# A change to a kernel

A Trainium2 kernel in Tile. Each change is traced through the code before it is run; then its result is given, and at the end why.

## The inputs

From the reference program:

~~~python
kernel_name = 'mk_conv_preact_d2_conv_nchw48_42d280'
~~~

The reference program's inputs, by name, type and shape:

~~~text
x: float32 [1, 48, 256, 256]
L0_conv_w_qkv: float32 [144, 48]
L0_conv_w_dw: float32 [144, 1, 3, 3]
L0_conv_temperature: float32 [8, 1, 1]
L0_conv_w_proj: float32 [48, 48]
L1_conv_Ws: float32 [3, 64, 64]
L1_conv_Hs: float32 [3, 64, 64]
L1_conv_Cs: float32 [3, 48, 48]
~~~

## The kernel

This version passes the check below. Parts that the changes do not touch are left out, as marked.

~~~python
import math
from contextlib import ExitStack
import concourse.bass as bass
import concourse.tile as tile
from concourse import mybir
from concourse._compat import with_exitstack
from concourse.masks import make_identity
F32 = mybir.dt.float32
F32R = mybir.dt.float32r
AF = mybir.ActivationFunctionType
ALU = mybir.AluOpType
AX = mybir.AxisListType
PSUM = bass.MemoryType.PSUM
DRAM = bass.MemoryType.DRAM
C = 48
H = W = 256
HALF = H // 2
P2 = 2 * C
SP3 = 4
PF = 128
KS = 4
KK = KS * KS
NH = 8
HD = C * KK // NH
NT = (H // KS) * (W // KS)
NBORDER = (H // KS + 2) * (W // KS + 2) - NT
EPS = 1e-5
TMAX = 60.0
CH = 7
CR = 9
HC = 3 * C // NH
NP1 = CH * HC
NZ = NP1 // 3
PX = W // KS
H0 = 2
M0 = H0 * HC
M1 = (NH - H0) * HC
GROUPS = [(0, H0), (H0, NH)]
NOT = 2
SR = 4
# ... lines 41 to 46 stand in the diff
    tc: tile.TileContext,
    x: bass.AP,
    w_qkvT: bass.AP,
    w_dw: bass.AP,
    temp: bass.AP,
    w_projT: bass.AP,
# ... lines 53 to 59 left out
):
    nc = tc.nc
    xc = x.rearrange("b c y x -> (b c) y x")
    oc = out.rearrange("b c y x -> (b c) y x")
    const = ctx.enter_context(tc.tile_pool(name="const", bufs=1))
    dram = ctx.enter_context(tc.tile_pool(name="dram", bufs=1, space=DRAM))
# ... lines 66 to 72 stand in the diff
    make_identity(nc, ident)
    plain = const.tile([128, 2], F32, name="plain")
    nc.vector.memset(plain[:, 0:1], 0.0)
    nc.vector.memset(plain[:, 1:2], 1.0)
    ones = const.tile([1, 1], F32, name="ones")
    nc.vector.memset(ones, 1.0)
    tb = const.tile([1, NH], F32, name="tb")
    nc.gpsimd.dma_start(out=tb, in_=temp.rearrange("h a b -> (a b) h"))
    rows_of = [[slice(s * 64 + k, (s + 1) * 64, SP3) for k in range(3)] for s in range(2)]
    plain = const.tile([128, 2], F32, name="plain")
    nc.vector.memset(plain[:, 0:1], 0.0)
    nc.vector.memset(plain[:, 1:2], 1.0)
    gm = const.tile([PF, PF], F32, name="gm")
    wq = const.tile([PF, 64], F32, name="wq")
    nc.vector.memset(wq, 0.0)
# ... lines 88 to 96 stand in the diff
        twice = ini.tile([C, 64 + C], F32, name="twice")
        nc.vector.memset(twice, 0.0)
        w48 = ini.tile([C, 3 * C], F32, name="w48")
        nc.gpsimd.dma_start(out=w48, in_=w_qkvT)
        g48 = ini.tile([C, C], F32, name="g48")
        nc.gpsimd.dma_start(out=g48, in_=gmat[0:C, 0:C])
        p48 = ini.tile([C, C], F32, name="p48")
        nc.gpsimd.dma_start(out=p48, in_=w_projT)
        unit = ident[:C, :C].rearrange("c (i k) -> c i k", k=3)
        for s in range(2):
# ... lines 107 to 109 left out
            nc.vector.tensor_copy(twice[:, s * 64 : s * 64 + C], ident[:C, :C])
        nc.vector.tensor_add(spread, one_half[:, 0], one_half[:, 1])
        def through(lhsT, rhs, more=()):
            ps = ips.tile([128, 512], F32, name="ips")
            ps = ps[: lhsT.shape[1], : rhs.shape[1]]
            pairs = [(lhsT, rhs), *more]
            for i, (a, b) in enumerate(pairs):
                nc.tensor.matmul(ps, lhsT=a, rhs=b, start=(i == 0), stop=(i + 1 == len(pairs)))
            return ps
        def by_head(w, h0, h1):
            return w.rearrange("p (z h e) -> p z h e", z=3, h=NH)[:, :, h0:h1]
        def mixed(w, n):
            return w[:, : n * HC].rearrange("p (h z e) -> p z h e", h=n, z=3)
        ps = through(spread, w48)
        nc.vector.tensor_copy(mixed(wq, H0), by_head(ps, 0, H0))
        ps = through(twice, w48)
        nc.vector.tensor_copy(mixed(wr, NH - H0), by_head(ps, H0, NH))
        nc.vector.tensor_copy(fold, through(one_half[:, 0], twice))
        gs = ini.tile([C, PF], F32, name="gs")
        nc.vector.tensor_copy(gs, through(g48, spread))
        nc.vector.tensor_copy(gm, through(spread, gs))
        wt = ini.tile([C, 2, P2], F32, name="wt")
        nc.vector.memset(wt, 0.0)
        ps = ips.tile([128, 512], F32, name="ips")
        nc.tensor.transpose(ps[:C, :C], p48, ident[:C, :C])
# ... lines 135 to 140 stand in the diff
            src = plain[:, int(value) : int(value) + 1].rearrange("p (u v) -> p u v", u=1)
            eng.copy(t, src.to_broadcast([128, a, b]))
# ... lines 143 to 156 stand in the diff
    rstd0 = const.tile([PF, 1], F32, name="rstd0")
# ... lines 158 to 167 stand in the diff
        pm = pspool.tile([PF, 1], F32, name="pm", tag="pstat")
        nc.tensor.matmul(pm, lhsT=gm, rhs=mv[:, 0:1], start=True, stop=True)
        behind()
        nc.vector.tensor_copy(mean, pm)
        d = pool.tile([PF, 1], F32, name="gsd")
        nc.vector.tensor_sub(d, mv[:, 0:1], mean)
        e = pool.tile([PF, 1], F32, name="gse")
        nc.vector.scalar_tensor_tensor(e, d, d, mv[:, 1:2], ALU.mult, ALU.add)
        pv = pspool.tile([PF, 1], F32, name="pv", tag="pstat")
        nc.tensor.matmul(pv, lhsT=gm, rhs=e, start=True, stop=True)
        behind()
# ... lines 179 to 181 left out
        nc.scalar.activation(g, f, AF.Sqrt)
        nc.vector.reciprocal(rstd, g)
    def both_halves(t, y, n):
        return [t[:, s * HALF + y : s * HALF + y + n, :] for s in range(2)]
    def begin(to, rows, engs, into=True):
        for k in range(3):
            for s in range(2):
                a, b = (to[rows_of[s][k]], rows[s][k::3])
                engs[s % len(engs)].dma_start(out=a if into else b, in_=b if into else a)
    order = [(3, 0), (3, 1), (2, 0), (2, 1), (1, 1), (1, 0), (0, 1), (0, 0)]
    def both_parts(t, k, y, n):
        yw, i = order[k]
        y += yw * WS + i * TP // PX * KS
        return [t[:, y + s * (WS // 2) : y + s * (WS // 2) + n, :] for s in range(2)]
    class Strip:
        def __init__(self, j):
            self.j = j
        def load(self):
            self.xs = cv.tile([64 + C, SR, W], F32, name="xs", bufs=2)
            for s, rows in enumerate(both_halves(xc, SR * self.j, SR)):
                nc.sync.dma_start(out=self.xs[s * 64 : s * 64 + C], in_=rows)
        def run(self, pool):
            self.ot = ots[self.j % len(ots)]
            for i in range(0, SR, 2):
                ps = pool.tile([128, 2, 512], F32, name="big")
                for s in range(2):
                    r = slice(s * 64, s * 64 + C)
                    nc.tensor.matmul(
                        ps[:M1, s, :],
# ... lines 211 to 215 left out
                nc.scalar.activation(
                    self.ot[:, :, i : i + 2, 1 : W + 1],
                    ps[:M1].rearrange("p s (a b) -> p s a b", a=2),
                    AF.Identity,
                    bias=bias[:M1, 1:2],
                )
        def store(self):
# ... lines 223 to 255 stand in the diff
                self.acc,
                self.pad[:, dy : dy + KS, dx : dx + W],
                dwt[:, self.h, tap : tap + 1],
                self.acc,
                ALU.mult,
# ... lines 261 to 267 stand in the diff
            nc.vector.tensor_reduce(self.ss, self.sq.rearrange("p a (x b) -> p x a b", b=KS), AX.XY, ALU.add)
# ... lines 269 to 284 stand in the diff
            z = self.pool.tile([NP1, PX], F32, name="z", bufs=self.bufs)
            nc.vector.tensor_mul(z, y, y)
            nc.vector.tensor_mul(z, z, n)
            nc.vector.scalar_tensor_tensor(z, z, -10.0 / 3.0, z, ALU.add, ALU.mult)
            nc.vector.scalar_tensor_tensor(y, z, 5.0, y, ALU.add, ALU.mult)
            nc.vector.tensor_mul(z, y, y)
            nc.vector.scalar_tensor_tensor(z, z, -0.5 * 0.375**2, n, ALU.mult, ALU.mult)
            nc.vector.scalar_tensor_tensor(y, z, 1.5, y, ALU.add, ALU.mult)
            nc.vector.tensor_scalar(y, y, nmul3[:, self.h : self.h + 1], nadd, ALU.mult, ALU.add)
            self.y = y
        def scale(self):
            acc = self.acc.rearrange("p a (x b) -> p a x b", b=KS)
            y = self.y.rearrange("p (u x v) -> p u x v", u=1, v=1).to_broadcast([NP1, KS, PX, KS])
            nc.vector.tensor_tensor(acc, acc, y, ALU.mult)
        def patches(self):
            self.o = self.pool.tile([NP1, KK, PX], F32, name="o", bufs=self.bufs)
            nc.scalar.copy(
                self.o.rearrange("p (a b) x -> p a b x", a=KS), self.acc.rearrange("p a (x b) -> p a b x", b=KS)
            )
        def high(self):
            self.oh = self.pool.tile([NP1, KK, PX], F32R, name="oh", bufs=self.bufs)
            nc.scalar.copy(self.oh, self.o)
        def low(self, eng=nc.vector):
            self.ol = self.pool.tile([NP1, KK, PX], F32R, name="ol", tag="t4", bufs=self.bufs)
            eng.tensor_sub(self.ol, self.o, self.oh.bitcast(F32))
        def store(self, parts=(0, 1, 2), eng=nc.gpsimd):
            px = slice(self.r * PX, (self.r + 1) * PX)
            for i in parts:
                p = slice(2 * NZ, NP1) if i == 2 else slice(0, 2 * NZ)
                eng.dma_start(
                    out=qkv[self.h][i].rearrange("z j (c k) n -> (z j c) k n", k=KK)[p, :, px],
                    in_=(self.o if i == 2 else (self.ol if i else self.oh).bitcast(F32))[p],
                )
# ... lines 318 to 346 stand in the diff
                nc.tensor.matmul(
                    ps[:, i, :],
                    lhsT=qt[:, r, q0 : q0 + 128],
                    rhs=kts[2 * j + i][:, r // 2, :],
                    start=(r == 0),
                    stop=(r == 2),
                )
    def depthwise_all(h):
        rows = [Depthwise(h, r) for r in range(CR + 1)]
        rows[0].load()
        for i, d in enumerate(rows):
            if i < CR:
                rows[i + 1].load()
            d.first()
            for t in range(1, 9):
# ... lines 362 to 408 stand in the diff
            for y in (0, H + 1):
                nc.gpsimd.dma_start(out=t[:, y, :], in_=zr[: (h1 - h0) * HC])
        xr = xnp.tile([PF, HALF, W], F32, name="xr")
        parts = [8, 24, 32, 32, 16, 8, 4, 4]
        st0 = cst.tile([PF, HALF * W // 512, 6], F32, name="st0")
        for i, LR in enumerate(parts):
            j = sum(parts[:i])
            fill(xr[:, j : j + LR, :], nc.vector if i in (0, 2) else nc.scalar)
            begin(xr[:, j : j + LR, :], both_halves(xc, j, LR), (nc.sync, nc.scalar))
        for j in range(0, HALF, 16):
            for i in range(0, 16, 2):
                nc.vector.bn_stats(st0[:, (j + i) // 2, :], xr[:, j + i : j + i + 2, :].rearrange("p a b -> p (a b)"))
        group_stats(st0, mean0, rstd0, cst, nps)
        for g, w in enumerate((wq, wr)):
            if g:
                both = cst.tile([64 + C, 2], F32, name="both")
                pf = nps.tile([64 + C, 2], F32, name="pf", tag="pstat")
# ... lines 426 to 429 left out
            m = w.shape[1]
            pb = nps.tile([128, 1], F32, name="pb0", tag="pstat")
            if g:
                nc.tensor.matmul(pb[:m], lhsT=w[:C], rhs=both[:C, 0:1], start=True, stop=True)
            for o in (0, 64) if g == 0 else ():
# ... lines 435 to 483 stand in the diff
                        y = c * QR + n * OR + i
                        nc.tensor.matmul(
                            ps[c * 64 : (c + 1) * 64, s, :],
                            lhsT=wq[r],
                            rhs=xr[r, y : y + 2, :].rearrange("p a b -> p (a b)"),
                            start=True,
# ... lines 490 to 496 stand in the diff
            for c in range(2):
# ... lines 498 to 503 stand in the diff
    NX = 3
    one = attention.enter_context(tc.tile_pool(name="one", bufs=2, space=PSUM))
    ots = [cv.tile([M1, 2, SR, W + 2], F32, name=f"ot{i}") for i in range(NOT)]
    def edges():
        for t in ots:
            nc.gpsimd.memset(t[:, :, :, 0:1], 0.0)
            nc.gpsimd.memset(t[:, :, :, W + 1 : W + 2], 0.0)
    with tc.If(nc.values_load(large) > 0):
        edges()
        with tc.tile_pool(name="sps", bufs=2, space=PSUM) as sps:
            for j in range(HALF // SR):
                w = Strip(j)
# ... lines 516 to 522 stand in the diff
        ) as mps:
            for h in range(NH):
                kts = []
                for m in range(NM):
                    kt = mk.tile([128, 2, 512], F32R, name="mkt")
                    load_keys(kt, h, m)
                    kts.append(kt)
                for nb in range(NB):
# ... lines 531 to 534 left out
                    for j in range(4):
                        ps = mps.tile([128, 2, 512], F32, name="mps")
                        logits(ps, qt, kts, nb % 2 * 128, j)
                        cut = mq.tile([128, 1024], F32, name="cut")
                        nc.vector.tensor_scalar(
                            cut, ps.rearrange("p a b -> p (a b)"), 1.0, 0.0, ALU.mult, ALU.max, accum_out=mx[:, j : j + 1]
                        )
# ... lines 542 to 549 stand in the diff
        NK = 4
        NS = 3
        LOADS = (1, 2, 4, 5, 7, 8)
        RP = TP // PX * KS
        NG = NB // G
        keys, queries, values, oaccs = {}, {}, {}, {}
        def load_key(h, m, eng=nc.sync):
            keys[h, m] = ah.tile([128, 2, 512], F32R, name="kt", bufs=14)
            load_keys(keys[h, m], h, m, eng)
        def load_query(h, g):
            queries[h, g] = ah.tile([128, 3, 256], F32R, name="qt", bufs=2)
# ... lines 561 to 567 stand in the diff
            for i in range(4):
                nc.tensor.transpose(ps[:, i, :], values[h, m][:, i * 128 : (i + 1) * 128], ident[:HD, :HD])
            vT = ah.tile([128, 4, HD], F32, name="vT", bufs=8)
            nc.scalar.copy(vT, ps)
            values[h, m] = vT
        border = ao.tile([128, 1], F32, name="border")
        nc.vector.memset(border, math.log(NBORDER))
        def scores(h, *nbs, behind=None):
            blocks = []
            for nb in nbs:
# ... lines 578 to 581 left out
                blocks.append((h, nb, e, zs))
            kts = [keys[h, m] for m in range(NM)]
            for j in range(4):
                for h, nb, e, zs in blocks:
                    b = h * NB + nb
                    ps = big.tile([128, 2, 512], F32, name="big")
                    logits(ps, queries[h, nb // 2], kts, nb % 2 * 128, j)
                    nc.scalar.activation(
                        e[:, j * 1024 : (j + 1) * 1024],
                        ps.rearrange("p a b -> p (a b)"),
# ... lines 592 to 595 left out
                if j == 0 and behind:
                    behind()
            return blocks
        def normalised(h, nb, e, zs):
            zt = asm.tile([128, 1], F32, name="zt")
            nc.vector.tensor_reduce(zt, zs, AX.X, ALU.add)
            rz = asm.tile([128, 1], F32, name="rz")
            nc.vector.reciprocal(rz, zt)
            vn = asm.tile([128, HD], F32, name="vn")
            nc.vector.tensor_scalar_mul(vn, values[h, nb // 4][:, nb % 4, :], rz)
            return e, vn
        def parts_of(slot):
            q, j = divmod(slot, NS)
            return q * (NS + 1) + j, q * (NS + 1) + NS, j
        def weigh(h, g, blocks, pair):
            ps = big.tile([128, 2, 512], F32, name="big")
            for u in range(2):
                m, last, j = parts_of(2 * pair + u)
                for i, (e, vn) in enumerate(blocks):
                    for p in range(NS + 1):
                        c, n = (p, m) if p < NS else (j, last)
                        nc.tensor.matmul(
                            ps[p * 32 : (p + 1) * 32, u, :],
# ... lines 619 to 623 left out
            if g == 0:
                oaccs[h, pair] = ao.tile([128, 2, 512], F32, name="oacc", bufs=4)
                nc.vector.tensor_copy(oaccs[h, pair], ps)
                return
            old = oaccs[h, pair]
            if h == NH - 1 and g == NG - 1 and pair == 2:
                oaccs[h, pair] = pe.tile([128, 2, 512], F32, name="last")
            nc.vector.tensor_add(oaccs[h, pair], ps, old)
        def store(h, pair):
            T = 512 // TP
# ... lines 634 to 639 stand in the diff
                    eng.dma_start(
                        out=rows.rearrange("t c n -> c t n"),
                        in_=oaccs[h, pair][p0:p1, u, :].rearrange("c (t n) -> c t n", t=T),
                    )
        def load_pot0(ki, half, c0, c1, eng):
            w, i = order[0]
            src = os_[(w * 2 + i) * 2 + half].rearrange("(c k) n -> c k n", k=KK)
            r = half * C
            eng.dma_start(out=pot0[ki][r + c0 : r + c1], in_=src[c0:c1, ki * KS : (ki + 1) * KS, :])
# ... lines 649 to 654 left out
        strips = [Strip(j) for j in range(HALF // SR)]
        with tc.manual_schedule():
            load_query(0, 1)
            strips[0].load()
            block, other = scores(0, 0, 1)
            for h in range(NH):
                more = h + 1 < NH
                rows = {r: Depthwise(h + 1, r) for r in range(CR + 1)} if more else {}
                for g in range(NG):
                    p, d, n = rows.get(g - 2), rows.get(g - 1), rows.get(g)
                    if not more and g == 0:
                        convolution.close()
                        early = ExitStack()
                        pe = early.enter_context(tc.tile_pool(name="pe", bufs=1, side="right"))
                        xts = [pe.tile([PF, RP, W], F32, name=f"xt{t}") for t in range(NX)]
                        for t in xts:
                            nc.gpsimd.memset(t, 1.0)
                        pot0 = [ah.tile([128, 2, 512], F32R, name="kt", bufs=14) for _ in range(KS)]
# ... lines 673 to 675 left out
                    if more and CR + 2 <= g < CR + 6:
                        for m in range(2 if g < CR + 5 else 1):
                            load_value(h + 1, (g - CR - 2) * 2 + m)
                    if h > 0 and g == 1:
                        load_value(h, NM - 1)
                    if more and CR + 3 <= g < CR + 6:
                        for m in range(2):
                            load_key(h + 1, (g - CR - 3) * 2 + m)
                    blocks = [normalised(*block)]
                    if h or g:
                        (other,) = scores(h, g * G + 1, behind=p and p.norm)
                    if p:
                        p.root()
# ... lines 689 to 693 left out
                    elif more:
                        load_query(h + 1, g + 2 - NG)
                    if p:
                        p.scale()
                    if d:
                        for t in range(1, 4):
                            d.tap(t)
                    if g + 1 < NG:
                        (block,) = scores(h, (g + 1) * G)
                    elif more:
                        (block,) = scores(h + 1, 0)
                    blocks.append(normalised(*other))
                    if d:
                        for t in range(4, 9):
                            d.tap(t)
# ... lines 709 to 755 left out
        def project(k, pot, part, xt, new):
            R = xt.shape[1]
            PY = R // KS
            xv = xt.rearrange("p (py ki) x -> p ki py x", ki=KS)
            for ki in range(KS):
                ps = new(PY)
# ... lines 762 to 774 left out
        def in_big(n):
            ps = big.tile([128, 2, 512], F32, name="big")
# ... lines 777 to 783 left out
    HW = WS // 2
    PR = 8
    NPC = HW // PR
    CF = 64
    units = [(yw, xh) for yw in range(H // WS) for xh in range(2)]
# ... lines 789 to 791 left out
    def load_piece(yw, i, s, y, n, eng):
        y0 = yw * WS + s * HW + i * PR + y
        for k in range(3):
            eng.dma_start(out=piece(yw, i)[rows_of[s][k], y : y + n, :], in_=x1s[k::3, y0 : y0 + n, :])
    with tc.tile_pool(name="pjx", bufs=1) as pjx, tc.tile_pool(name="pj", bufs=1) as pj, tc.tile_pool(name="pjs", bufs=1) as pjs, tc.tile_pool(
        name="pps", bufs=3, space=PSUM
    ) as pps, tc.tile_pool(name="pp1", bufs=1, space=PSUM) as pp1:
# ... lines 799 to 811 left out
        at = pjs.tile([64, PF], F32, name="at")
# ... lines 813 to 819 left out
        for k, xus_k in enumerate(xus, 1):
            yw, i = order[k]
            ot = pots[k % 3]
# ... lines 823 to 841 left out
        with tc.manual_schedule(engines={mybir.EngineType.PE}):
# ... lines 843 to 856 left out
    with tc.tile_pool(name="lz", bufs=2) as lz, tc.tile_pool(name="lr", bufs=6) as lr, tc.tile_pool(name="ly", bufs=2) as ly, tc.tile_pool(name="ps1", bufs=2, space=PSUM) as ps1, tc.tile_pool(
        name="ps2", bufs=1, space=PSUM
    ) as ps2, tc.tile_pool(name="ps3", bufs=1, space=PSUM) as ps3:
# ... lines 860 to 895 left out
        def over_c(u):
# ... lines 897 to 899 left out
            for p in range(NPC):
                xq = piece(yw, p)
                for g, (y0, n) in enumerate(((0, 3), (3, 3), (6, 2))):
# ... lines 903 to 914 left out
                    to, src = zv[:, :, y : y + n, :], pa[:, :, : n * T3 * C].rearrange("p s (y k) -> p s y k", y=n)
                    copy = nc.scalar.copy if (p * 3 + g) % (4 if u else 2) == 1 else nc.vector.tensor_copy
# ... lines 917 to 953 left out
        def residual(u, q, pc):
# ... lines 955 to 957 left out
            rv = rt[:, :, cols].rearrange("p (s i) x -> p s i x", s=2)
# ... lines 959 to 966 left out
        with tc.manual_schedule():
# ... lines 968 to 973 left out
            late = None
            for u in range(NU):
                yw, xh = units[u]
                ahead = over_c(u + 1) if u + 1 < NU else iter(())
                for q in range(NQ):
# ... lines 979 to 989 left out
                    late = u, q
            over_h(*late)
def kernel(**inputs):
# ... lines 993 to 996 left out
    half = _np.arange(P2) // C
# ... lines 998 to 1017 left out
    for name, a in given:
        a = _np.ascontiguousarray(a)
        arrays[f"in_{name}_dram"] = a
        args.append(nc.dram_tensor(f"in_{name}_dram", a.shape, mybir.dt.from_np(a.dtype), kind="ExternalInput").ap())
    args.append(nc.dram_tensor("out_0_dram", (1, C, H, W), F32, kind="ExternalOutput").ap())
# ... lines 1023 to 1026 left out
~~~

## The check

Each version is built for the chip and then run in the instruction-level simulator with its race detector on. The run must end, and the outputs must be finite and agree with the reference within bounds. A version can fail by a data race, a semaphore race, a deadlock, NaN or inf, wrong values, a read of memory that it has not written, or a refusal by the build. The simulator fills memory that was never written with NaN and refuses most reads of bytes that still belong to an earlier tile. Tile gives a tile its slot at its first write; tiles of one tag take their slots in the order in which the code first writes them, while other ready work may be reordered; a deadlock over slots is found when the kernel is built.

## Change 1, to the kernel above

~~~diff
--- before.py
+++ after.py
@@ -41,6 +41,12 @@
 TP = 256
 T3 = 3
 WS = 64
+HE = HC // 3
+BR = 16
+BQ = 4
+QR = HALF // 2
+BI = (BR + 2) * HE
+BN = 4 * PX
 @with_exitstack
 def conv_preact_kernel(
     ctx: ExitStack,
@@ -66,7 +72,8 @@
     TR = 2 * CR * KS + (CH - 1) * CR * KS
     CN = CR * PX
     t1 = [dram.tile([(h1 - h0) * HC, TR, W + 2], F32, name=f"t1_{h0}") for h0, h1 in GROUPS]
-    qkv = [dram.tile([3, 3, CH, HD, CN + PX], F32, name=f"qkv{h}") for h in range(NH)]
+    qkv = [None] + [dram.tile([3, 3, CH, HD, CN + PX], F32, name=f"qkv{h}") for h in range(1, NH)]
+    qkv0 = dram.tile([3, 3, 4, HD, BQ, BN], F32, name="qkv0")
     os_ = dram.tile([NT // TP, C * KK, TP], F32, name="os_")
     x1s = dram.tile([C, H, W], F32, name="x1s")
     ident = const.tile([128, 128], F32, name="ident")
@@ -88,9 +95,17 @@
     wr = const.tile([64 + C, M1], F32, name="wr")
     wp = const.tile([P2, PF], F32, name="wp")
     spread = const.tile([C, PF], F32, name="spread")
+    same = const.tile([NP1, NP1], F32, name="same")
+    nmul = const.tile([NP1, NH], F32, name="nmul")
+    nadd = const.tile([NP1, 1], F32, name="nadd")
+    nmul3 = const.tile([NP1, NH], F32, name="nmul3")
     taps = ExitStack()
     early_only = taps.enter_context(tc.tile_pool(name="diag", bufs=1))
     fold = early_only.tile([PF, 64 + C], F32, name="fold")
+    band = early_only.tile([BI, 3, 3, HD], F32, name="band")
+    same4 = early_only.tile([HD, HD], F32, name="same4")
+    temp0 = early_only.tile([HD, 1], F32, name="temp0")
+    dws = w_dw.rearrange("(z h e) i a b -> z e h (i a b)", z=3, h=NH)
     with tc.tile_pool(name="ini", bufs=1, side="right") as ini, tc.tile_pool(name="ips", bufs=2, space=PSUM) as ips:
         one_half = ini.tile([C, 2, PF], F32, name="half")
         nc.vector.memset(one_half, 0.0)
@@ -135,6 +150,75 @@
         for s in range(2):
             nc.vector.tensor_copy(wt[:, s, s * C : (s + 1) * C], ps[:C, :C])
         nc.vector.tensor_copy(wp, through(wt[:, 0], one_half[:, 0], [(wt[:, 1], one_half[:, 1])]))
+        w27 = ini.tile([HE, 3, 9], F32, name="w27")
+        for z in range(3):
+            nc.gpsimd.dma_start(out=w27[:, z, :], in_=dws[z][:, 0, :])
+        pick6 = ini.tile([HE, BR + 2, HE], F32, name="pick6")
+        nc.vector.tensor_copy(
+            pick6, ident[:HE, :HE].rearrange("k (u c) -> k u c", u=1).to_broadcast([HE, BR + 2, HE])
+        )
+        dwk = ini.tile([BI, 3, 3, 3], F32, name="dwk")
+        nc.vector.tensor_copy(
+            dwk.rearrange("p z a b -> p (z a b)"),
+            through(pick6.rearrange("k y c -> k (y c)"), w27.rearrange("c z t -> c (z t)")),
+        )
+        moved = ini.tile([BI, 3, HD], F32, name="moved")
+        for dy in range(3):
+            nc.vector.tensor_copy(
+                moved[:, dy, :].rearrange("p (l c k) -> p l c k", l=4, c=HE),
+                ident[:BI, dy * HE : dy * HE + HD].rearrange("p (l k c) -> p l c k", l=4, c=HE),
+            )
+        for z in range(3):
+            for dx in range(3):
+                to = band[:, z, dx, :]
+                for dy in range(3):
+                    at = moved[:, dy, :]
+                    if dy == 0:
+                        nc.vector.tensor_scalar_mul(to, at, dwk[:, z, dy, dx : dx + 1])
+                    else:
+                        nc.vector.scalar_tensor_tensor(to, at, dwk[:, z, dy, dx : dx + 1], to, ALU.mult, ALU.add)
+        pick4 = ini.tile([4, 4, HD // 4], F32, name="pick4")
+        nc.vector.tensor_copy(
+            pick4, ident[:4, :4].rearrange("k (l u) -> k l u", u=1).to_broadcast([4, 4, HD // 4])
+        )
+        pick4 = pick4.rearrange("k l u -> k (l u)")
+        nc.vector.tensor_copy(same4, through(pick4, pick4))
+        tabs = const.tile([1, 2], F32, name="tabs")
+        nc.vector.tensor_reduce(tabs[:, 0:1], tb, AX.X, ALU.max)
+        nc.vector.tensor_reduce(tabs[:, 1:2], tb, AX.X, ALU.min, negate=True)
+        tlarge = const.tile([1, 1], F32, name="tlarge")
+        nc.vector.tensor_reduce(tlarge, tabs, AX.X, ALU.max)
+        large = const.tile([1, 1], mybir.dt.int32, name="large")
+        nc.vector.tensor_single_scalar(large, tlarge, TMAX, ALU.is_gt)
+        pick = ini.tile([2 * CH, NP1], F32, name="pick")
+        nc.vector.memset(pick, 0.0)
+        nc.vector.tensor_copy(
+            pick.rearrange("k (z j c) -> k z j c", j=CH, z=3)[:, 0:2],
+            ident[: 2 * CH, : 2 * CH]
+            .rearrange("k (z j u) -> k z j u", j=CH, u=1)
+            .to_broadcast([2 * CH, 2, CH, 6]),
+        )
+        pk = ips.tile([128, 512], F32, name="ips")[:NP1, :NP1]
+        nc.tensor.matmul(pk, lhsT=pick, rhs=pick, start=True, stop=True)
+        nc.vector.tensor_copy(same, pk)
+        row = ini.tile([1, NH + 1, NP1], F32, name="row")
+        rv = row.rearrange("u i (z j c) -> u i z j c", j=CH, z=3)
+        nc.vector.memset(row, 0.0)
+        for i in range(NH):
+            nc.vector.tensor_copy(
+                rv[:, i, 0], tb[:, i : i + 1].rearrange("u (j c) -> u j c", j=1).to_broadcast([1, CH, 6])
+            )
+        nc.vector.memset(rv[:, :NH, 1], 1.0)
+        nc.vector.memset(rv[:, NH, 2], 1.0)
+        pr = ips.tile([128, 512], F32, name="ips")[:NP1, : NH + 1]
+        for i in range(NH + 1):
+            nc.tensor.matmul(pr[:, i : i + 1], lhsT=row[:, i, :], rhs=ones, start=True, stop=True)
+        nc.vector.tensor_copy(nmul, pr[:, :NH])
+        nc.vector.tensor_copy(nadd, pr[:, NH : NH + 1])
+        nc.vector.tensor_scalar_mul(nmul3, nmul, 0.375)
+        one4 = ini.tile([1, HD], F32, name="one4")
+        nc.vector.memset(one4, 1.0)
+        nc.vector.tensor_copy(temp0, through(one4, tb[:, 0:1]))
     def fill(t, eng, value=0.0):
         if eng is nc.scalar:
             _, a, b = t.shape
@@ -143,14 +227,10 @@
         else:
             eng.memset(t, value)
     dwt = const.tile([NP1, NH, 9], F32, name="dwt")
-    dws = w_dw.rearrange("(z h e) i a b -> z e h (i a b)", z=3, h=NH)
     for z in range(3):
         for j in range(CH):
             p = (z * CH + j) * 6
             nc.gpsimd.dma_start(out=dwt[p : p + 6], in_=dws[z])
-    diag = early_only.tile([NP1, 9, NP1], F32, name="diag")
-    for t in range(9):
-        nc.gpsimd.tensor_scalar_mul(diag[:, t, :], ident[:NP1, :NP1], dwt[:, 0, t : t + 1])
     nmx = const.tile([128, NH * NT // 128], F32, name="nmx")
     nc.vector.memset(nmx, 0.0)
     mean0 = const.tile([PF, 1], F32, name="mean0")
@@ -158,10 +238,6 @@
     mean1 = const.tile([PF, 1], F32, name="mean1")
     rstd1 = const.tile([PF, 1], F32, name="rstd1")
     bias = const.tile([128, 2], F32, name="bias")
-    same = const.tile([NP1, NP1], F32, name="same")
-    nmul = const.tile([NP1, NH], F32, name="nmul")
-    nadd = const.tile([NP1, 1], F32, name="nadd")
-    nmul3 = const.tile([NP1, NH], F32, name="nmul3")
     def group_stats(st, mean, rstd, pool, pspool, behind=lambda: None):
         mv = pool.tile([PF, 2], F32, name="mv")
         nc.vector.bn_aggr(mv, st.rearrange("p n s -> p (n s)"))
@@ -223,33 +299,20 @@
             for s, rows in enumerate(both_halves(t1[1][:, 1:, :], SR * self.j, SR)):
                 nc.sync.dma_start(out=rows, in_=self.ot[:, s])
     class Depthwise:
-        def __init__(self, h, r, pool=None):
+        def __init__(self, h, r):
             self.h, self.r = h, r
-            self.pool, self.bufs = (pool, 4) if pool else (cv, 1)
-        def load(self, engs=(nc.sync,)):
+            self.pool, self.bufs = cv, 1
+        def load(self):
             g = [i for i, (h0, h1) in enumerate(GROUPS) if h0 <= self.h < h1][0]
             c0 = (self.h - GROUPS[g][0]) * HC
             self.pad = self.pool.tile([NP1, KS + 2, W + 2], F32, name="pad", bufs=2 * self.bufs)
             rows = t1[g][c0 : c0 + HC, self.r * KS : self.r * KS + CH * CR * KS, :]
             rows = rows.rearrange("(z c) (j y) x -> z j c y x", z=3, j=CH)[:, :, :, : KS + 2, :]
             for z in range(3):
-                engs[z % len(engs)].dma_start(out=self.pad[z * NZ : (z + 1) * NZ], in_=rows[z])
+                nc.sync.dma_start(out=self.pad[z * NZ : (z + 1) * NZ], in_=rows[z])
         def first(self):
             self.acc = self.pool.tile([NP1, KS, W], F32, name="acc", bufs=2)
             nc.scalar.mul(self.acc, self.pad[:, 0:KS, 0:W], dwt[:, self.h, 0:1])
-        def taps_on_tensor(self, diag, ps):
-            for i in range(2):
-                for tap in range(9):
-                    dy, dx = divmod(tap, 3)
-                    y = dy + 2 * i
-                    nc.tensor.matmul(
-                        ps[:, i, :],
-                        lhsT=diag[:, tap, :],
-                        rhs=self.pad[:, y : y + 2, dx : dx + W],
-                        start=(tap == 0),
-                        stop=(tap == 8),
-                    )
-            self.acc = ps.rearrange("p i (a x) -> p (i a) x", a=2)
         def tap(self, tap):
             dy, dx = divmod(tap, 3)
             nc.vector.scalar_tensor_tensor(
@@ -261,7 +324,7 @@
                 ALU.add,
             )
         def square(self):
-            self.sq = self.pool.tile([NP1, KS, W], F32, name="sq", tag="t4" if self.bufs == 1 else "sq", bufs=self.bufs)
+            self.sq = self.pool.tile([NP1, KS, W], F32, name="sq", tag="t4", bufs=self.bufs)
             nc.scalar.activation(self.sq, self.acc, AF.Square)
         def reduce(self):
             self.ss = self.pool.tile([NP1, PX], F32, name="ss", bufs=self.bufs)
@@ -269,16 +332,10 @@
         def norm(self):
             self.pn = one.tile([NP1, PX], F32, name="pn", tag="one")
             nc.tensor.matmul(self.pn, lhsT=same, rhs=self.ss, start=True, stop=True)
-        def root(self, on_scalar=False):
+        def root(self):
             n = self.pool.tile([NP1, PX], F32, name="n", bufs=2)
             nc.vector.tensor_scalar_max(n, self.pn, 1e-24)
             y = self.pool.tile([NP1, PX], F32, name="y", bufs=2)
-            if on_scalar:
-                nc.scalar.activation(n, n, AF.Sqrt)
-                nc.vector.reciprocal(y, n)
-                nc.vector.tensor_scalar(y, y, nmul[:, self.h : self.h + 1], nadd, ALU.mult, ALU.add)
-                self.y = y
-                return
             nc.vector.tensor_scalar(
                 y.bitcast(mybir.dt.int32), n.bitcast(mybir.dt.int32), -0.5, 1597463007.0, ALU.mult, ALU.add
             )
@@ -318,29 +375,33 @@
     NB = NT // 128
     G = 2
     NM = NT // 512
-    def load(to, src, n0, n1, eng=nc.sync):
+    def load(to, h, i, z, n0, n1, eng=nc.sync, r0=0, r1=HD):
+        if h == 0:
+            b, n = divmod(n0, KS * BN)
+            src = qkv0[i, z].rearrange("l r b n -> b r l n")[b, r0:r1, n // BN : (n + n1 - n0) // BN, :]
+            eng.dma_start(out=to.rearrange("p (l n) -> p l n", n=BN), in_=src)
+            return
+        src = qkv[h][i, z]
         n = n0
         while n < n1:
             j = min(n // CN, CH - 1)
             m = min(n1, (j + 1) * CN if j < CH - 1 else NT)
-            eng.dma_start(out=to[:, n - n0 : m - n0], in_=src[j, :, n - j * CN : m - j * CN])
+            eng.dma_start(out=to[:, n - n0 : m - n0], in_=src[j, r0:r1, n - j * CN : m - j * CN])
             n = m
     def load_keys(kt, h, m, eng=nc.sync):
         col = m * 512, (m + 1) * 512
-        k0, k1 = (qkv[h][i, 1] for i in range(2))
         to = kt.bitcast(F32)
-        load(to[0:HD, 0, :], k0, *col, eng)
-        load(to[HD:128, 0, :], k1[:, 0:32], *col, eng)
-        load(to[0:64, 1, :], k1[:, 32:], *col, eng)
-        load(to[64:128, 1, :], k1[:, 32:], *col, eng)
+        load(to[0:HD, 0, :], h, 0, 1, *col, eng)
+        load(to[HD:128, 0, :], h, 1, 1, *col, eng, 0, 32)
+        load(to[0:64, 1, :], h, 1, 1, *col, eng, 32)
+        load(to[64:128, 1, :], h, 1, 1, *col, eng, 32)
     def load_queries(qt, h, g):
         col = g * 256, (g + 1) * 256
         to = qt.bitcast(F32)
         for i in range(2):
-            qi = qkv[h][i, 0]
-            load(to[0:HD, i, :], qi, *col)
-            load(to[HD:128, i, :], qi[:, 0:32], *col)
-            load(to[i * 64 : (i + 1) * 64, 2, :], qi[:, 32:], *col)
+            load(to[0:HD, i, :], h, i, 0, *col)
+            load(to[HD:128, i, :], h, i, 0, *col, nc.sync, 0, 32)
+            load(to[i * 64 : (i + 1) * 64, 2, :], h, i, 0, *col, nc.sync, 32)
     def logits(ps, qt, kts, q0, j):
         for i in range(2):
             for r in range(3):
@@ -362,47 +423,72 @@
                 d.tap(t)
             for f in (d.square, d.reduce, d.norm, d.root, d.scale, d.patches, d.high, d.low, d.store):
                 f()
-    def depthwise_first():
-        with tc.tile_pool(name="dg", bufs=1) as dg, tc.tile_pool(name="dps", bufs=3, space=PSUM) as dps:
-            rows = [Depthwise(0, r, dg) for r in range(CR + 1)]
-            on_tensor = [r for r in range(CR + 1) if r % 2 == 0 or r == CR]
-            def on_row(r):
-                if r in on_tensor:
-                    rows[r].taps_on_tensor(diag, dps.tile([NP1, 2, 512], F32, name="dps"))
-                else:
-                    rows[r].first()
-                    for t in range(1, 9):
-                        rows[r].tap(t)
-            for d in rows[:2]:
-                d.load((nc.sync, nc.scalar))
-            for d in rows[2:6]:
-                d.load()
-            with tc.manual_schedule(engines={mybir.EngineType.PE}):
-                on_row(0)
-                for i in range(0, CR + 1, 2):
-                    if i + 1 not in on_tensor:
-                        on_row(i + 1)
-                    on_row(min(i + 2, CR))
-                    for d in rows[i + 6 : i + 8]:
-                        d.load()
-                    for d in rows[i : i + 2]:
-                        late = d.r >= CR - 1
-                        d.square()
-                        d.reduce()
-                        d.norm()
-                        d.root(on_scalar=True)
-                        d.scale()
-                        d.patches()
-                        d.high()
-                        d.store((0,), nc.sync)
-                        d.low(nc.vector if late else nc.gpsimd)
-                        d.store((1,), nc.sync if late else nc.gpsimd)
-                        d.store((2,), nc.gpsimd if late else nc.sync)
+    class Banded:
+        def __init__(self, b, z, pad, spare):
+            self.b, self.z, self.pad, self.spare = b, z, pad, spare
+        def load(self):
+            rows = t1[0][self.z * HE : (self.z + 1) * HE]
+            for q in range(4):
+                y = q * QR + self.b * BR
+                nc.sync.dma_start(
+                    out=self.pad[0 : BR * HE, q, :], in_=rows[:, y : y + BR, :].rearrange("c y x -> y c x")
+                )
+            for y in range(BR, BR + 2):
+                y0 = self.b * BR + y
+                nc.sync.dma_start(out=self.pad[y * HE : (y + 1) * HE], in_=rows[:, y0 : y0 + 3 * QR + 1 : QR, :])
+        def taps(self, pool, half):
+            if half == 0:
+                self.ps = pool.tile([HD, 2, 512], F32, name="bps")
+            to = self.ps[:, half, :].rearrange("p (q k x) -> p q x k", q=2, k=KS)
+            for dx in range(3):
+                nc.tensor.matmul(
+                    to,
+                    lhsT=band[:, self.z, dx, :],
+                    rhs=self.pad[:, half * 2 : half * 2 + 2, dx : dx + W].rearrange("p q (x k) -> p q x k", k=KS),
+                    start=(dx == 0),
+                    stop=(dx == 2),
+                )
+            self.acc = self.ps.rearrange("p i (q k x) -> p (i q) k x", q=2, k=KS)
+        def square(self):
+            self.sq = self.spare["sq"]
+            nc.scalar.activation(
+                self.sq.rearrange("p q n -> p (q n)"), self.ps.rearrange("p i n -> p (i n)"), AF.Square
+            )
+        def reduce(self):
+            self.ss = small.tile([HD, 4, PX], F32, name="ss4")
+            nc.vector.tensor_reduce(self.ss, self.sq.rearrange("p q (k x) -> p q x k", k=KS), AX.X, ALU.add)
+        def norm(self, pool):
+            self.pn = pool.tile([HD, BN], F32, name="pn4")
+            nc.tensor.matmul(self.pn, lhsT=same4, rhs=self.ss.rearrange("p q x -> p (q x)"), start=True, stop=True)
+        def root(self):
+            n = small.tile([HD, BN], F32, name="n4")
+            nc.vector.tensor_scalar_max(n, self.pn, 1e-24)
+            nc.scalar.activation(n, n, AF.Sqrt)
+            self.y = small.tile([HD, BN], F32, name="y4")
+            nc.vector.reciprocal(self.y, n)
+            if self.z == 0:
+                nc.vector.tensor_scalar_mul(self.y, self.y, temp0)
+        def scale(self):
+            self.o = self.spare["o"]
+            y = self.y.rearrange("p (q u x) -> p q u x", q=4, u=1).to_broadcast([HD, 4, KS, PX])
+            nc.vector.tensor_tensor(self.o.rearrange("p k (q x) -> p q k x", q=4), self.acc, y, ALU.mult)
+        def copy(self):
+            self.o = self.spare["o"]
+            nc.scalar.copy(self.o.rearrange("p k (q x) -> p q k x", q=4), self.acc)
+        def high(self):
+            self.oh = self.spare["oh"].bitcast(F32R)
+            nc.scalar.copy(self.oh, self.o)
+        def low(self):
+            self.ol = self.spare["ol"].bitcast(F32R)
+            nc.vector.tensor_sub(self.ol, self.o, self.oh.bitcast(F32))
+        def store(self, i, eng):
+            o = (self.o if i == 2 else (self.ol if i else self.oh).bitcast(F32))
+            eng.dma_start(out=qkv0[i, self.z].rearrange("l (a k) b n -> b (l a) k n", k=KS)[self.b], in_=o)
     with tc.tile_pool(name="xn", bufs=1) as xnp, tc.tile_pool(name="cst", bufs=1) as cst, tc.tile_pool(
         name="oip", bufs=1
-    ) as oip, tc.tile_pool(
-        name="nps", bufs=2, space=PSUM
-    ) as nps, tc.tile_pool(name="pw", bufs=3, space=PSUM) as pw:
+    ) as oip, tc.tile_pool(name="small", bufs=2) as small, tc.tile_pool(
+        name="nps", bufs=1, space=PSUM
+    ) as nps, tc.tile_pool(name="pw", bufs=1, space=PSUM) as pw, tc.tile_pool(name="pu", bufs=2, space=PSUM) as pu:
         zr = cst.tile([128, W + 2], F32, name="zr")
         nc.gpsimd.memset(zr, 0.0)
         for (h0, h1), t in zip(GROUPS, t1):
@@ -435,49 +521,19 @@
                 nc.tensor.matmul(pb[o : o + m], lhsT=w[:64], rhs=mean0[:64], start=True, stop=True)
             m = 128 if g == 0 else m
             nc.vector.tensor_scalar_mul(bias[:m, g : g + 1], pb[:m], -1.0)
-        tabs = const.tile([1, 2], F32, name="tabs")
-        nc.vector.tensor_reduce(tabs[:, 0:1], tb, AX.X, ALU.max)
-        nc.vector.tensor_reduce(tabs[:, 1:2], tb, AX.X, ALU.min, negate=True)
-        tlarge = const.tile([1, 1], F32, name="tlarge")
-        nc.vector.tensor_reduce(tlarge, tabs, AX.X, ALU.max)
-        large = const.tile([1, 1], mybir.dt.int32, name="large")
-        nc.vector.tensor_single_scalar(large, tlarge, TMAX, ALU.is_gt)
-        pick = cst.tile([2 * CH, NP1], F32, name="pick")
-        nc.vector.memset(pick, 0.0)
-        nc.vector.tensor_copy(
-            pick.rearrange("k (z j c) -> k z j c", j=CH, z=3)[:, 0:2],
-            ident[: 2 * CH, : 2 * CH]
-            .rearrange("k (z j u) -> k z j u", j=CH, u=1)
-            .to_broadcast([2 * CH, 2, CH, 6]),
-        )
-        pk = nps.tile([NP1, NP1], F32, name="pk", tag="pstat")
-        nc.tensor.matmul(pk, lhsT=pick, rhs=pick, start=True, stop=True)
-        nc.vector.tensor_copy(same, pk)
-        row = cst.tile([1, NH + 1, NP1], F32, name="row")
-        rv = row.rearrange("u i (z j c) -> u i z j c", j=CH, z=3)
-        nc.vector.memset(row, 0.0)
-        for i in range(NH):
-            nc.vector.tensor_copy(
-                rv[:, i, 0], tb[:, i : i + 1].rearrange("u (j c) -> u j c", j=1).to_broadcast([1, CH, 6])
-            )
-        nc.vector.memset(rv[:, :NH, 1], 1.0)
-        nc.vector.memset(rv[:, NH, 2], 1.0)
-        pr = nps.tile([NP1, NH + 1], F32, name="pr", tag="pstat")
-        for i in range(NH + 1):
-            nc.tensor.matmul(pr[:, i : i + 1], lhsT=row[:, i, :], rhs=ones, start=True, stop=True)
-        nc.vector.tensor_copy(nmul, pr[:, :NH])
-        nc.vector.tensor_copy(nadd, pr[:, NH : NH + 1])
-        nc.vector.tensor_scalar_mul(nmul3, nmul, 0.375)
         OR = 4
-        QR = HALF // 2
-        ois = [oip.tile([128, 2, OR, W + 2], F32, name=f"oi{i}") for i in range(5)]
+        NQ1 = QR // OR
+        ois = [oip.tile([128, 2, OR, W + 2], F32, name=f"oi{i}") for i in range(4)]
         for t in ois:
             nc.gpsimd.memset(t[:, :, :, 0:1], 0.0)
             nc.gpsimd.memset(t[:, :, :, W + 1 : W + 2], 0.0)
-        for n in range(QR // OR):
-            ot = ois[n % len(ois)]
+        done = []
+        def mix(n):
+            ot = ois[len(done) % len(ois)]
+            first = len(done) < AHEAD
             for i in range(0, OR, 2):
-                ps = pw.tile([128, 2, 512], F32, name="pw")
+                of = pu if first and (len(done) * 2 + i // 2) % 3 else pw
+                ps = of.tile([128, 2, 512], F32, name="pw", tag="bps" if of is pu else "pw")
                 for c in range(2):
                     for s in range(2):
                         r = slice(s * 64, (s + 1) * 64)
@@ -490,7 +546,7 @@
                             stop=True,
                         )
                 dst, src = ot[:, :, i : i + 2, 1 : W + 1], ps.rearrange("p s (a b) -> p s a b", a=2)
-                if i:
+                if i and first:
                     nc.vector.tensor_scalar_add(dst, src, bias[:, 0:1])
                 else:
                     nc.scalar.activation(dst, src, AF.Identity, bias=bias[:, 0:1])
@@ -498,6 +554,55 @@
                 to = t1[0][:, 1 : H + 1, :].rearrange("c (s y) x -> c s y x", s=2)
                 to = to[:, :, c * QR + n * OR : c * QR + (n + 1) * OR, :]
                 (nc.gpsimd if c else nc.sync).dma_start(out=to, in_=ot[c * 64 : c * 64 + M0])
+            done.append(n)
+        def spare(p, y, n=4):
+            return xr[:p, y : y + n, :].rearrange("p a b -> p (a b)")
+        AHEAD = 8
+        pads = [spare(BI, y, 5)[:, : 4 * (W + 2)].rearrange("p (q x) -> p q x", q=4) for y in (60, 65, 70, 75)]
+        spares = [
+            {k: spare(HD, y).rearrange("p (q n) -> p q n", q=4) for k, y in ys.items()}
+            for ys in (dict(sq=8, o=0, oh=16, ol=124), dict(sq=12, o=4, oh=80, ol=20))
+        ]
+        units = []
+        for b in range(BQ):
+            for z in (1, 0, 2):
+                units.append(Banded(b, z, pads[len(units) % len(pads)], spares[len(units) % 2]))
+        behind = {0: [7], 1: [8], 2: [9, 10], 3: [11], 4: [12], 5: [13], 6: [14]}
+        LEAD = 3
+        with tc.manual_schedule():
+            for n in [NQ1 - 1, *range(AHEAD - 1)]:
+                mix(n)
+                if n == 5:
+                    for u in units[:LEAD]:
+                        u.load()
+            for k, u in enumerate([*units, None]):
+                before = units[k - 1] if k else None
+                scaled = before and before.z < 2
+                if u:
+                    u.taps(pu, 0)
+                if scaled:
+                    before.norm(nps)
+                    before.root()
+                    before.scale()
+                for n in behind.get(k, ()):
+                    mix(n)
+                if scaled:
+                    before.high()
+                    before.store(0, nc.scalar)
+                if u:
+                    u.taps(pu, 1)
+                    if k + LEAD < len(units):
+                        units[k + LEAD].load()
+                if scaled:
+                    before.low()
+                    before.store(1, nc.gpsimd)
+                if u and u.z < 2:
+                    u.square()
+                    u.reduce()
+                elif u:
+                    u.copy()
+                    u.store(2, nc.scalar)
+    taps.close()
     attention = ExitStack()
     convolution = ExitStack()
     cv = convolution.enter_context(tc.tile_pool(name="cv", bufs=1, side="right"))
@@ -516,7 +621,7 @@
                 w.load()
                 w.run(sps)
                 w.store()
-        for h in range(NH):
+        for h in range(1, NH):
             depthwise_all(h)
         with tc.tile_pool(name="mk", bufs=NM) as mk, tc.tile_pool(name="mq", bufs=2) as mq, tc.tile_pool(
             name="mps", bufs=2, space=PSUM
@@ -542,8 +647,6 @@
                     b = h * NB + nb
                     nc.vector.tensor_reduce(nmx[:, b : b + 1], mx, AX.X, ALU.max, negate=True)
     edges()
-    depthwise_first()
-    taps.close()
     with tc.tile_pool(name="ahead", bufs=2) as ah, tc.tile_pool(name="ae", bufs=3) as ae, tc.tile_pool(
         name="asm", bufs=6
     ) as asm, tc.tile_pool(name="ao", bufs=1) as ao, tc.tile_pool(name="big", bufs=3, space=PSUM) as big:
@@ -561,7 +664,7 @@
             load_queries(queries[h, g], h, g)
         def load_value(h, m):
             vt = ah.tile([HD, 4 * 128], F32, name="vt")
-            load(vt, qkv[h][2, 2], m * 512, (m + 1) * 512)
+            load(vt, h, 2, 2, m * 512, (m + 1) * 512)
             values[h, m] = vt
         def turn(h, m):
             ps = one.tile([128, 4, HD], F32, name="pst", tag="one")
@@ -634,6 +737,15 @@
             for u in range(2):
                 m, last, j = parts_of(2 * pair + u)
                 for p0, p1, n, c in ((0, HD, m, 0), (HD, 128, last, j * 32)):
+                    if h == 0:
+                        b, l = n // 2, n % 2 * 2
+                        rows = os_.rearrange("(q w) r (l x) -> w r l q x", w=4, x=PX)[b % 2 * 2 + b // 2]
+                        for v in range(2):
+                            nc.gpsimd.dma_start(
+                                out=rows[c : c + p1 - p0, l + v],
+                                in_=oaccs[h, pair][p0:p1, u, v * BN : (v + 1) * BN].rearrange("c (q x) -> c q x", q=4),
+                            )
+                        continue
                     rows = os_.rearrange("(w t v) c n -> w v t c n", v=2, t=T)[n // 2, n % 2]
                     rows = rows[:, h * HD + c : h * HD + c + p1 - p0, :]
                     eng = (nc.sync, nc.scalar, nc.gpsimd)[(2 * pair + u) % 3] if h == NH - 1 else nc.gpsimd
~~~

### Trace

1. The diff, in order.
- New constants: HE=6, BR=16, BQ=4, QR=64, BI=108, BN=256. Derived: HC=18, HD=96, NP1=126, PX=64, CR=9.
- `qkv[0]` becomes None, and DRAM tile `qkv0` is added.
- `band`, `same4` and `temp0` are added in the `diag` pool. `same`, `nmul`, `nadd` and `nmul3` are declared earlier.
- The set-up code moves into the `ini` block (tag `ips`, 2 slots). `diag` is removed.
- `Depthwise` loses its pool option, and its `load` the engine option.
- `load`, `load_keys` and `load_queries` take a head. Head 0 reads `qkv0`.
- `depthwise_first` is replaced by `Banded`, whose buffers are views of `xr`.
- PSUM pools are now nps 1, pw 1, pu 2. `ois` goes from 5 to 4.
- The mixing loop becomes `mix(n)` interleaved with banded units under `manual_schedule()`.
- `taps.close()` moves up, and `store` gets a head-0 branch.

2. Set-up operands. `through(pick6 [6,108], w27 [6,27])` gives [108,27], copied into `dwk` [108,3,3,3]. The slice `ident[:BI, dy*6 : dy*6+96]` ends at column 108 at most. `same4` is [4,96]ᵀ·[4,96] = [96,96]. `temp0` is [1,96]ᵀ·[1,1]. `tb`, `ones` and `ident` are written above this block. `pk` and `pr` use the two `ips` slots after earlier results have been copied out. All are legal: SBUF operands, PSUM output, VectorE evacuation.

3. PSUM in the xn block. nps holds tags `pstat` and `pn4`, one bank each. pw holds [128,2,512] fp32, two banks. pu holds tag `bps`, two slots of two banks. The sum is 2+2+4 = 8 banks, which is all the Trainium skill gives per partition. Each matmul stays within one bank: `self.ps[:, half, :]` is 512 fp32.

4. SBUF in the same block. One `oi` is 2*4*258*4 = 8256 bytes, so dropping one frees 8256, and `diag` frees 4536. `small` adds 2*3*1024 = 6144 bytes, `band` 1152, `same4` 384. The footprint shrinks.

5. Could the views of `xr` overwrite input still to be mixed? `mix(n)` reads rows 4n..4n+3 and 64+4n..64+4n+3. The pads take rows 60–79: mixes 15, 0, 1, 2, 3. The spares take 8–11 (2), 0–3 (0), 16–19 (4), 124–127 (15), 12–15 (3), 4–7 (1), 80–83 (4) and 20–23 (5). The first loop runs `[NQ1 - 1, *range(AHEAD - 1)]` = 15, 0..6, and loads only begin at `if n == 5`. All those rows have been consumed in program order, and Tile orders accesses of the one tile `xr`. No clobber there.

6. Do pads and PSUM slots recycle in time? Unit k+3 takes pad (k+3)%4, last used by unit k-1, whose taps were issued one trip earlier. `bps` slots: unit k+2's taps(0) needs unit k's slot; unit k was scaled in trip k+1, or copied in trip k. Both precede it, so no slot cycle shows.

7. Does each `Banded.load` read rows of `t1[0]` already written? The writer is `to = t1[0][:, 1 : H + 1, :]`, then rows `c * QR + n * OR` in each half s. Mix n therefore writes padded rows 64q+1+4n .. 64q+4+4n for all four quarters q. The reader takes padded rows 64q+16b .. 64q+16b+15, plus `y0 = self.b * BR + y` for y=16, 17.

8. Band 0 needs padded rows 64q .. 64q+17. Row 64q comes from mix 15 of the quarter before (row 0 from the zero fill). Rows 1..16 come from mixes 0–3 and row 17 from mix 4. Units 0–2 are loaded after mix 5, so these are written.

9. Band 1 is units 3, 4, 5, since `for z in (1, 0, 2)` gives three units per band. It needs padded rows 64q+16 .. 64q+33. Row 64q+33 = 64q+1+4*8 is the first row of mix 8. When is unit 3 loaded? At k=0: taps(pu,0), then `behind[0]` = [7] runs mix(7), then taps(pu,1), then `k + LEAD` = 3 gives `units[3].load()`. Mixes issued so far are 15 and 0..7, covering rows up to 64q+32. Mix 8 is in `behind[1]`, one trip later.

10. Could something else have written row 33? The zero fill is `for y in (0, H + 1)`, rows 0 and 257 only. The Strip path writes `t1[1]`. No printed line writes rows 33, 97, 161, 225 of `t1[0]` before mix(8). Tile derives its semaphores from trace order, so the later write becomes a write-after-read that waits for this load. On the `nc.sync` queue the manual schedule keeps the load ahead too. The read is thus ordered first: not a race, but a certain read of DRAM never written. The load at y=17 puts those bytes in pad partitions 102–107, which lie inside the 108-row contraction of `band`.

11. Zero weights do not hide it, since NaN times zero is NaN in the contraction; every output of unit 3 would be spoiled. Band 2 repeats the pattern: unit 6 loads at k=3 after mix 11, yet its last row 64q+49 is mix 12, issued at k=4. Band 3's unit 9 loads at k=6 after mix 14; its rows 64q+48..64q+65 come from mixes 11–15 and mix 0 of the next quarter (row 257 from the zero fill for q=3), all written.

12. Remaining places. Store `l (a k) b n -> b (l a) k n` gives [96,4,256] against `o` [96,4,256]. Head-0 load `divmod(n0, 1024)` with 512 or 256 columns yields two or one `l` slices, matching `to`. In `store`, `b % 2 * 2 + b // 2` matches the (t v) swap of the other heads. No further fault appears in them.

13. Weighing: the unwritten rows are met on every schedule, at unit 3's load, before any output. NaN in the products is the consequence; the primary event is the read of memory not yet written. The forecast is a failure by that read.

Verdict before the run: it reads memory that it has not written, or goes out of bounds (chance of passing: 4 in 100).

### Result

The version produced NaN or inf.

~~~text
NonfiniteError: t1_0_60 has 6192 nan elements, 100%
~~~

## Trying a fix

Steps 9 to 11 found it. The 6192 NaN elements of `t1_0` equal 6 channels * 4 quarters * 258 columns: unit 3's load at `y=17`, before mix 8. Mix 8 must precede that load, and mix 12 unit 6's; `behind` sets both, leaving `LEAD` intact.

~~~diff
--- before.py
+++ after.py
@@ -568,5 +568,5 @@
             for z in (1, 0, 2):
                 units.append(Banded(b, z, pads[len(units) % len(pads)], spares[len(units) % 2]))
-        behind = {0: [7], 1: [8], 2: [9, 10], 3: [11], 4: [12], 5: [13], 6: [14]}
+        behind = {0: [7, 8], 1: [9], 2: [10, 11], 3: [12], 4: [13], 5: [14]}
         LEAD = 3
         with tc.manual_schedule():
~~~

Mix 8 now precedes unit 3's load, mix 12 unit 6's, and mix 14 unit 9's, so every band row has its writer first. Mixes 7 to 14 read rows 28–59 and 92–123 of `xr`, clear of all pads and spares. The single `pw` slot already takes two mixes in one trip. No tile or space is added. The remaining risk is a value or race fault in the banded path that the NaN stop hid. Chance of passing: 90 in 100.

The patched version passed the check.

The pass confirms that the changed order gives each banded load its rows first; the patched version was not run on a chip. The patch cures the fault and keeps the interleaving. Only mixes 8 and 12 had to move past a load: mix 14 at k = 6 already came before unit 9's load, yet the mixes now end at k = 5. The mix 12 half was not tested alone.

## Why change 1 failed

Dependencies follow the order of issue, so a write issued after a load waits for that load and cannot supply it. Before the change, the loop `for n in range(QR // OR):` issued every mix before `depthwise_first()` issued its loads. A chip would meet the fault too (not run): the load would take whatever DRAM held before.

The trace in hindsight. The forecast was right about the cause and the NaN; the check reported the NaN itself, where step 13 had named "a failure by that read". Step 9 decided it, by counting mix 8 against unit 3's load at k = 0, and step 10 closed the other writers among the printed lines.

One number is false. Step 4: "`band` 1152". The tile is 3*3*96 fp32 = 3456 bytes per partition. The footprint still shrinks, because 8256 + 4536 bytes leave and 6144 + 3456 + 384 + 4 arrive.

The second place named, unit 6 in step 11, is also mended in the patched version, which issues mix 12 at k = 3 before that load; no run met it by itself.

To carry over. When a producer loop is interleaved with banded consumers that read halo rows, compute all the rows each prefetched load reads, halo rows included, and check that every iteration writing one of them is issued before that load, not merely before its compute.
